# Start-up schedule of the first block: one more weight chunk prepared before the main loop, and a third staging buffer for the first x1 evacuations

A Trainium2 kernel in raw Bass, reviewed for correctness before it was run.

## The reference

~~~python
import numpy as np
import jax
import jax.numpy as jnp
def _softmax(x, axis=-1):
    return jax.nn.softmax(x, axis=axis)
def _gelu(x):
    return jax.nn.gelu(x, approximate=True)
def _silu(x):
    return jax.nn.silu(x)
def _sigmoid(x):
    return jax.nn.sigmoid(x)
def _layernorm(x, axis=-1, eps=1e-05):
    m = jnp.mean(x, axis=axis, keepdims=True)
    v = jnp.var(x, axis=axis, keepdims=True)
    return (x - m) / jnp.sqrt(v + eps)
def _scatter_add(tgt, idx, src, axis=0):
    return tgt.at[idx].add(src)
def _segment_sum(src, seg, n):
    return jax.ops.segment_sum(src, seg, n)
kernel_name = 'mk_adaln_ffn_d1_seqx_r4_ce48df'
def setup_inputs(seed: int=0):
    np.random.seed(seed)
    _w = jnp.asarray
    def _rec_inputs():
        import jax
        import jax.numpy as jnp
        _rk = jax.random.key(seed)
        x = -8.015e-05 + 0.9999 * jax.random.normal(jax.random.fold_in(_rk, 1), (64, 64, 512), jnp.float32)
        _lenS = 64 - jax.random.randint(jax.random.fold_in(_rk, 7), (64,), 0, max(1, 64 // 4) + 1, jnp.int32)
        _lenS2 = 64 - jax.random.randint(jax.random.fold_in(_rk, 8), (64,), 0, max(1, 64 // 4) + 1, jnp.int32)
        cond_1024 = 0.00191187 + 0.999416 * jax.random.normal(jax.random.fold_in(_rk, 11), (64, 256), jnp.float32)
        return (x, cond_1024)
    x, cond_1024 = _rec_inputs()
    def _L0_cond_setup():
        import jax, jax.numpy as jnp
        import numpy as np
        B, N, V_DIM, Q_DIM = (64, 100, 512, 256)
        key = jax.random.key(seed)
        k1, k2, k3, k4 = jax.random.split(key, 4)
        v = jax.random.normal(k1, (B, N, V_DIM), dtype=jnp.float32)
        q = jax.random.normal(k2, (B, Q_DIM), dtype=jnp.float32)
        W3 = jax.random.normal(k3, (Q_DIM, V_DIM), dtype=jnp.float32) * (1.0 / np.sqrt(Q_DIM))
        b3 = jnp.zeros((V_DIM,), dtype=jnp.float32)
        W2 = jax.random.normal(k4, (V_DIM, V_DIM), dtype=jnp.float32) * (1.0 / np.sqrt(V_DIM))
        b2 = jnp.zeros((V_DIM,), dtype=jnp.float32)
        return {'v': v, 'q': q, 'W3': W3, 'b3': b3, 'W2': W2, 'b2': b2}
    _L0_cond_all = _L0_cond_setup()
    _L0_cond_in = {k: v for k, v in _L0_cond_all.items() if k in ('W3', 'b3', 'W2', 'b2')}
    del _L0_cond_all
    def _L0_ffn_setup():
        import jax, jax.numpy as jnp
        import numpy as np
        BLOCK = 64
        def dequant4bit(q, scale):
            return (q.astype(jnp.float32) - 7.5) * jnp.repeat(scale, BLOCK, axis=1)
        key = jax.random.key(seed)
        ks = jax.random.split(key, 11)
        B, S, D, H, R = (4, 512, 512, 2048, 16)
        return {'x1': jax.random.normal(ks[0], (B, S, D), jnp.float32), 'w_up_q': jax.random.randint(ks[1], (H, D), 0, 16, dtype=jnp.int32), 'w_up_scale': jax.random.uniform(ks[2], (H, D // BLOCK), jnp.float32) * 0.02, 'b_up': jax.random.normal(ks[3], (H,), jnp.float32) * 0.01, 'w_up_lora_a': jax.random.normal(ks[4], (D, R), jnp.float32) * 0.02, 'w_up_lora_b': jax.random.normal(ks[5], (R, H), jnp.float32) * 0.02, 'w_down_q': jax.random.randint(ks[6], (D, H), 0, 16, dtype=jnp.int32), 'w_down_scale': jax.random.uniform(ks[7], (D, H // BLOCK), jnp.float32) * 0.02, 'b_down': jax.random.normal(ks[8], (D,), jnp.float32) * 0.01, 'w_down_lora_a': jax.random.normal(ks[9], (H, R), jnp.float32) * 0.02, 'w_down_lora_b': jax.random.normal(ks[10], (R, D), jnp.float32) * 0.02}
    _L0_ffn_all = _L0_ffn_setup()
    _L0_ffn_in = {k: v for k, v in _L0_ffn_all.items() if k in ('w_up_q', 'w_up_scale', 'b_up', 'w_up_lora_a', 'w_up_lora_b', 'w_down_q', 'w_down_scale', 'b_down', 'w_down_lora_a', 'w_down_lora_b')}
    del _L0_ffn_all
    return {'x': x, 'cond_1024': cond_1024, 'L0_cond_W3': _L0_cond_in['W3'], 'L0_cond_b3': _L0_cond_in['b3'], 'L0_cond_W2': _L0_cond_in['W2'], 'L0_cond_b2': _L0_cond_in['b2'], 'L0_ffn_w_up_q': _L0_ffn_in['w_up_q'], 'L0_ffn_w_up_scale': _L0_ffn_in['w_up_scale'], 'L0_ffn_b_up': _L0_ffn_in['b_up'], 'L0_ffn_w_up_lora_a': _L0_ffn_in['w_up_lora_a'], 'L0_ffn_w_up_lora_b': _L0_ffn_in['w_up_lora_b'], 'L0_ffn_w_down_q': _L0_ffn_in['w_down_q'], 'L0_ffn_w_down_scale': _L0_ffn_in['w_down_scale'], 'L0_ffn_b_down': _L0_ffn_in['b_down'], 'L0_ffn_w_down_lora_a': _L0_ffn_in['w_down_lora_a'], 'L0_ffn_w_down_lora_b': _L0_ffn_in['w_down_lora_b']}
def reference(x, cond_1024, L0_cond_W3, L0_cond_b3, L0_cond_W2, L0_cond_b2, L0_ffn_w_up_q, L0_ffn_w_up_scale, L0_ffn_b_up, L0_ffn_w_up_lora_a, L0_ffn_w_up_lora_b, L0_ffn_w_down_q, L0_ffn_w_down_scale, L0_ffn_b_down, L0_ffn_w_down_lora_a, L0_ffn_w_down_lora_b):
    import jax
    import jax.numpy as jnp
    def _L0_cond_ref(v, q, W3, b3, W2, b2):
        import jax, jax.numpy as jnp
        import numpy as np
        B, N, V_DIM, Q_DIM = (64, 100, 512, 256)
        q_emb = jax.nn.relu(q @ W3 + b3)
        n = v.shape[1]
        v_sum = jnp.sum(v, axis=1, keepdims=True)
        x = (n * v + v_sum) * q_emb[:, None, :]
        return jax.nn.relu(x @ W2 + b2)
    def _L0_ffn_ref(x1, w_up_q, w_up_scale, b_up, w_up_lora_a, w_up_lora_b, w_down_q, w_down_scale, b_down, w_down_lora_a, w_down_lora_b):
        import jax, jax.numpy as jnp
        import numpy as np
        BLOCK = 64
        def dequant4bit(q, scale):
            return (q.astype(jnp.float32) - 7.5) * jnp.repeat(scale, BLOCK, axis=1)
        w_up = dequant4bit(w_up_q, w_up_scale).T
        y1 = x1 @ w_up + b_up + x1 @ w_up_lora_a @ w_up_lora_b
        x2 = jax.nn.relu(y1)
        w_down = dequant4bit(w_down_q, w_down_scale).T
        y2 = x2 @ w_down + b_down + x2 @ w_down_lora_a @ w_down_lora_b
        return y2
    x = x + _L0_ffn_ref(_L0_cond_ref(x, cond_1024, L0_cond_W3, L0_cond_b3, L0_cond_W2, L0_cond_b2), L0_ffn_w_up_q, L0_ffn_w_up_scale, L0_ffn_b_up, L0_ffn_w_up_lora_a, L0_ffn_w_up_lora_b, L0_ffn_w_down_q, L0_ffn_w_down_scale, L0_ffn_b_down, L0_ffn_w_down_lora_a, L0_ffn_w_down_lora_b)
    return x
_drawn_inputs = setup_inputs
def setup_inputs(seed=0):
    import zlib
    import numpy as np
    out = dict(_drawn_inputs(seed))
    spreads = {'L0_cond_b3': (0.0, 0.1), 'L0_cond_b2': (0.0, 2.0)}
    factors = {'L0_ffn_b_up': 200.0, 'L0_ffn_b_down': 200.0}
    for name, (base, spread) in spreads.items():
        noise = np.random.default_rng([zlib.crc32(name.encode()), seed]).standard_normal(out[name].shape)
        drawn = base * np.exp(spread * noise) if base else spread * noise
        out[name] = jnp.asarray(drawn.astype(out[name].dtype))
    for name, factor in factors.items():
        out[name] = (out[name] * factor).astype(out[name].dtype)
    return out
~~~

## The kernel before

This version passed the check below.

~~~python
from contextlib import ExitStack
import concourse.bass as bass
from concourse import mybir
P = 128
QUAD = 32
BANK = 512
PARTS = 3
ALU = mybir.AluOpType
ACT = mybir.ActivationFunctionType
AXIS_X = mybir.AxisListType.X
F32 = mybir.dt.float32
F32R = mybir.dt.float32r
I32 = mybir.dt.int32
def adaln_ffn(nc, x, cond, w3, w2, biases, q_up, q_down, narrow, records, out):
    BLOCKS, _, KD, ROWS = x.shape
    KC, BATCH = cond.shape[1], cond.shape[2]
    D = KD * P
    NH = q_up.shape[1]
    SEQ = 64
    PER_BLOCK = ROWS // SEQ
    ZERO_POINT = 7.5
    X2_SLOTS, XM_SLOTS, FULL_SLOTS = 3, 2, 2
    LAG = 2
    HELD = NH - LAG
    EVACS = NH + KD
    GROUPS = [(0, 2), (2, 4), (4, 8), (8, 12), (12, NH)]
    ONE, PAIR, DOWN = range(3)
    pairs = [(PAIR, t, half) for t in range(2, NH, 2) for half in range(2)]
    downs = [(DOWN, t) for t in range(NH)]
    CHUNKS = [(ONE, 0), (ONE, 1)] + pairs[:2]
    for n in range(NH):
        CHUNKS += downs[n:n + 1] + pairs[n + 2:n + 3]
    UP_NEEDS = [1 + max(e for e, c in enumerate(CHUNKS) if c[0] != DOWN and c[1] == (t if t < 2 else t - t % 2))
                for t in range(NH)]
    DOWN_NEEDS = [1 + CHUNKS.index((DOWN, t)) for t in range(NH)]
    PRODUCTS = []
    for t in range(NH):
        PRODUCTS += [("up", t)] + [("down", t - LAG)] * (t >= LAG)
    AHEAD, DOUBLE = 2, 2
    MADE_AFTER = [[e for e in ([AHEAD + 2 * i, AHEAD + 2 * i + 1] if i < DOUBLE else [AHEAD + DOUBLE + i])
                   if e < len(CHUNKS)] for i in range(len(PRODUCTS))]
    assert ROWS == BANK and BLOCKS >= 3 and KD == 4 and sum(map(len, MADE_AFTER)) == len(CHUNKS) - AHEAD
    SUM_AFTER = [("up", 4 + 2 * k) for k in range(KD)]
    SHIFT_AFTER = [("down", 4 + 2 * k - LAG) for k in range(KD)]
    MODULATE_AFTER = [("up", 5 + 2 * k) for k in range(KD)]
    SPLIT_AFTER = [("up", NH - XM_SLOTS + k) for k in range(XM_SLOTS)]
    def records_needed(e):
        last = CHUNKS[e][1] + (CHUNKS[e][0] == PAIR)
        return next(g for g, (a, b) in enumerate(GROUPS) if a <= last < b) + 1
    with ExitStack() as ctx:
        base = (nc.sbuf_base + 63) // 64 * 64
        size = {}
        place = {}
        at = base
        for name, count in [
            ("w_up_hi", NH * D), ("w_up_lo", NH * D), ("w_down_hi", NH * D), ("w_down_lo", NH * D),
            ("w2_hi", KD * D), ("w2_lo", KD * D), ("x_in", KD * ROWS), ("res", KD * ROWS),
            ("xm_hi", XM_SLOTS * ROWS), ("xm_lo", XM_SLOTS * ROWS), ("x1_hi", KD * ROWS), ("x1_lo", KD * ROWS),
            ("x2_hi", X2_SLOTS * ROWS), ("x2_lo", X2_SLOTS * ROWS), ("full", FULL_SLOTS * ROWS),
            ("gate", KD * BATCH), ("sums", KD * PER_BLOCK), ("biases", biases.shape[1]), ("narrow", 3 * D),
        ]:
            place[name] = at
            at += (4 * count + 31) // 32 * 32
        ctx.enter_context(nc.sbuf_tensor("arena", [P, (at - nc.sbuf_base + 3) // 4 + 8], F32))
        def sb(name, shape, dt, over=None, skip=0):
            return nc.alloc_sbuf_tensor_at(name, shape, dt, offset=place[over or name] + skip)
        w_up_hi = sb("w_up_hi", [P, NH, KD, P], F32R)
        w_up_lo = sb("w_up_lo", [P, NH, KD, P], F32R)
        w_down_hi = sb("w_down_hi", [P, NH, D], F32R)
        w_down_lo = sb("w_down_lo", [P, NH, D], F32R)
        w2_hi = sb("w2_hi", [P, KD, D], F32R)
        w2_lo = sb("w2_lo", [P, KD, D], F32R)
        x_in = sb("x_in", [P, KD, ROWS], F32)
        res = sb("res", [P, KD, ROWS], F32)
        xm_hi = sb("xm_hi", [P, XM_SLOTS, ROWS], F32R)
        xm_lo = sb("xm_lo", [P, XM_SLOTS, ROWS], F32R)
        x1_hi = sb("x1_hi", [P, KD, ROWS], F32R)
        x1_lo = sb("x1_lo", [P, KD, ROWS], F32R)
        x2_hi = sb("x2_hi", [P, X2_SLOTS, ROWS], F32R)
        x2_lo = sb("x2_lo", [P, X2_SLOTS, ROWS], F32R)
        full = sb("full", [P, FULL_SLOTS, ROWS], F32)
        gate = sb("gate", [P, KD, BATCH], F32)
        sums = sb("sums", [P, KD, PER_BLOCK], F32)
        bias = sb("biases", [P, biases.shape[1]], F32)
        b_up, b_down = bias[:, 0:NH], bias[:, NH:NH + KD]
        b2, b3 = bias[:, NH + KD:NH + 2 * KD], bias[:, NH + 2 * KD:NH + 3 * KD]
        narrow_r = sb("narrow", [P, 3, D], F32R)
        lora_up, scale_down, lora_down = narrow_r[:, 0, :], narrow_r[:, 1, :], narrow_r[:, 2, :]
        codes_up = sb("codes_up", [P, NH, D], I32, over="w_up_lo")
        codes_down = sb("codes_down", [P, NH, D], I32, over="w_down_lo")
        REC = 3 * P
        REC_SKIP = 4 * NH * (D - REC)
        raw_narrow = sb("raw_narrow", [P, 4, D], F32, over="w_up_hi")
        raw_records = sb("raw_records", [P, NH, REC], F32, over="w_up_hi", skip=REC_SKIP)
        record = sb("record", [P, NH, REC], F32R, over="w_down_hi", skip=REC_SKIP)
        raw_w2 = sb("raw_w2", [P, KD, D], F32, over="w_down_hi")
        assert 4 * 4 * D <= REC_SKIP
        weight = sb("weight", [P, 2, D], F32, over="res")
        expand_up = sb("expand_up", [P, D], F32R, over="res", skip=2 * 4 * D)
        raw_w3 = sb("raw_w3", [P, KC, D], F32, over="x2_hi")
        raw_cond = sb("raw_cond", [P, KC, BATCH], F32, over="x2_lo")
        acc = [ctx.enter_context(nc.psum_tensor(f"acc{m}", [P, BANK], F32)) for m in range(KD)]
        up_ps = [ctx.enter_context(nc.psum_tensor(f"up_ps{m}", [P, BANK], F32)) for m in range(2)]
        scale_ps = ctx.enter_context(nc.psum_tensor("scale_ps", [P, BANK], F32))
        lora_ps = ctx.enter_context(nc.psum_tensor("lora_ps", [P, BANK], F32))
        w2_ps = [up_ps[0], up_ps[1], scale_ps, lora_ps]
        def sem(name):
            return ctx.enter_context(nc.semaphore(name))
        cond_loaded, bias_loaded, narrow_loaded = sem("cond_loaded"), sem("bias_loaded"), sem("narrow_loaded")
        w2_loaded = [sem(f"w2_loaded{k}") for k in range(KD)]
        record_loaded = [sem(f"record_loaded{g}") for g in range(len(GROUPS))]
        codes_loaded = [sem(f"codes_loaded{g}") for g in range(len(GROUPS))]
        x_loaded = [sem(f"x_loaded{k}") for k in range(KD)]
        res_loaded, out_stored = sem("res_loaded"), sem("out_stored")
        w2_cast, w2_split = sem("w2_cast"), sem("w2_split")
        narrow_cast, lora_up_split, lora_down_split, scale_down_split = (
            sem("narrow_cast"), sem("lora_up_split"), sem("lora_down_split"), sem("scale_down_split"))
        record_cast, record_split = sem("record_cast"), sem("record_split")
        gate_ready, gate_done = sem("gate_ready"), sem("gate_done")
        table_loaded = sem("table_loaded")
        scale_ready, lora_ready = sem("scale_ready"), sem("lora_ready")
        dequant_done, weight_full, weight_hi, weight_ready = (
            sem("dequant_done"), sem("weight_full"), sem("weight_hi"), sem("weight_ready"))
        summed, shifted, modulated = sem("summed"), sem("shifted"), sem("modulated")
        xm_hi_done, xm_split = sem("xm_hi_done"), sem("xm_split")
        w2_step_done = sem("w2_step_done")
        product_ready, relu_done, act_split = sem("product_ready"), sem("relu_done"), sem("act_split")
        act_hi_done = sem("act_hi_done")
        x1_even_hi, x1_odd_hi = sem("x1_even_hi"), sem("x1_odd_hi")
        down_done = sem("down_done")
        acc_done, out_ready = sem("acc_done"), sem("out_ready")
        codes_up4 = codes_up[:].rearrange("p t (k h) -> p t k h", h=P)
        def part_of(e, up_weights, down_weights):
            form, t = CHUNKS[e][:2]
            if form == DOWN:
                return down_weights[:, t, :]
            if form == ONE:
                return up_weights[:, t].rearrange("p k h -> p (k h)")
            half = CHUNKS[e][2]
            return up_weights[:, t:t + 2, 2 * half:2 * half + 2, :].rearrange("p t k h -> p t (k h)")
        def like(e, bank):
            return bank[:].rearrange("p (t c) -> p t c", t=2) if CHUNKS[e][0] == PAIR else bank[:]
        def scratch(e):
            return like(e, weight[:, e % 2, :])
        block = ctx.enter_context(nc.Block())
        @block.sync
        def _(sp):
            def load_x(b):
                for k in range(KD):
                    sp.dma_start(x_in[:, k, :], x[b, :, k, :]).then_inc(x_loaded[k], 16)
            def load_res(b):
                sp.dma_start(res[:], x[b]).then_inc(res_loaded, 16)
            def store(b):
                for m in range(KD):
                    sp.wait_ge(out_ready, b * KD + m + 1)
                    sp.dma_start(out[b, :, m, :], res[:, m, :]).then_inc(out_stored, 16)
            def load_group(g):
                a, b = GROUPS[g]
                sp.dma_start(raw_records[:, a:b, :], records[:, a:b, :]).then_inc(record_loaded[g], 16)
            def load_codes(g):
                a, b = GROUPS[g]
                sp.dma_start(codes_up[:, a:b, :], q_up[:, a:b, :]).then_inc(codes_loaded[g], 16)
                sp.dma_start(codes_down[:, a:b, :], q_down[:, a:b, :]).then_inc(codes_loaded[g], 16)
            for k in range(KD):
                sp.dma_start(x_in[:, k, :], x[0, :, k, :]).then_inc(x_loaded[k], 16)
                if k == 0:
                    sp.dma_start(raw_w3[:], w3[:]).then_inc(cond_loaded, 16)
                if k < KD - 1:
                    sp.dma_start(raw_w2[:, k, :], w2[:, k, :]).then_inc(w2_loaded[k], 16)
            sp.dma_start(raw_narrow[:], narrow[:]).then_inc(narrow_loaded, 16)
            load_group(0)
            sp.dma_start(raw_w2[:, KD - 1, :], w2[:, KD - 1, :]).then_inc(w2_loaded[KD - 1], 16)
            load_codes(0)
            for g in range(1, len(GROUPS)):
                load_group(g)
                load_codes(g)
            sp.wait_ge(xm_split, KD)
            load_x(1)
            sp.wait_ge(weight_ready, len(CHUNKS))
            load_res(0)
            store(0)
            with sp.Fori(1, BLOCKS - 1) as b:
                sp.wait_ge(xm_split, b * KD + KD)
                load_x(b + 1)
                sp.wait_ge(out_stored, b * (16 * KD))
                load_res(b)
                store(b)
            sp.wait_ge(out_stored, (BLOCKS - 1) * (16 * KD))
            load_res(BLOCKS - 1)
            store(BLOCKS - 1)
            sp.wait_ge(out_stored, BLOCKS * 16 * KD)
        @block.scalar
        def _(act):
            def relu_tile(source, bias_col, n, slot, hi, hi_done=act_hi_done):
                whole = full[:, slot % FULL_SLOTS, :]
                act.wait_ge(product_ready, n + 1)
                if not (isinstance(n, int) and n < FULL_SLOTS):
                    act.wait_ge(act_split, n - FULL_SLOTS + 1)
                act.activation(whole, source, ACT.Relu, bias=bias_col).then_inc(relu_done, 1)
                if hi is not None:
                    act.wait_ge(relu_done, n + 1)
                    act.copy(hi, whole).then_inc(hi_done, 1)
            def weight_high(e):
                act.wait_ge(weight_full, e + 1)
                act.copy(part_of(e, w_up_hi, w_down_hi), scratch(e)).then_inc(weight_hi, 1)
            def cast_records(g):
                a, b = GROUPS[g]
                act.wait_ge(record_loaded[g], 16)
                act.copy(record[:, a:b, :], raw_records[:, a:b, :]).then_inc(record_cast, 1)
            act.dma_start(raw_cond[:], cond[:]).then_inc(cond_loaded, 16)
            act.dma_start(bias[:], biases[:]).then_inc(bias_loaded, 16)
            act.wait_ge(bias_loaded, 16)
            act.activation(sums[:, 0, 0:KD], b3, ACT.Relu).then_inc(table_loaded, 1)
            act.wait_ge(gate_ready, 1)
            act.activation(gate[:, 0, :], w2_ps[0][:, 0:BATCH], ACT.Relu, bias=b3[:, 0:1]).then_inc(gate_done, 1)
            for k in range(KD):
                if k > 0:
                    act.wait_ge(gate_ready, k + 1)
                    act.activation(gate[:, k, :], w2_ps[k][:, 0:BATCH], ACT.Relu, bias=b3[:, k:k + 1]).then_inc(gate_done, 1)
                if k < KD - 1:
                    act.wait_ge(w2_loaded[k], 16)
                    act.copy(w2_hi[:, k, :], raw_w2[:, k, :]).then_inc(w2_cast, 1)
            act.wait_ge(narrow_loaded, 16)
            act.copy(expand_up[:], raw_narrow[:, 0, :]).then_inc(narrow_cast, 1)
            act.copy(lora_up, raw_narrow[:, 1, :]).then_inc(narrow_cast, 1)
            cast_records(0)
            act.wait_ge(w2_loaded[KD - 1], 16)
            act.copy(w2_hi[:, KD - 1, :], raw_w2[:, KD - 1, :]).then_inc(w2_cast, 1)
            act.copy(narrow_r[:, 1:3, :], raw_narrow[:, 2:4, :]).then_inc(narrow_cast, 1)
            cast_records(1)
            for m in range(KD):
                relu_tile(acc[m][:], b2[:, m:m + 1], m, m, x1_hi[:, m, :] if m % 2 == 0 else None, x1_even_hi)
                if m == 0:
                    weight_high(0)
            cast_records(2)
            weight_high(1)
            def body(b, first, last):
                for i, (kind, j) in enumerate(PRODUCTS):
                    if kind == "up":
                        if j >= X2_SLOTS:
                            act.wait_ge(down_done, b * (NH - 1) + (j - X2_SLOTS + 1))
                        relu_tile(up_ps[j % 2][:], b_up[:, j:j + 1], b * EVACS + (KD + j), j, x2_hi[:, j % X2_SLOTS, :])
                    if first:
                        for e in MADE_AFTER[i]:
                            weight_high(e)
                        if i in (2, 4):
                            cast_records(2 + i // 2)
                if not last:
                    for m in range(KD):
                        relu_tile(w2_ps[m][:], b2[:, m:m + 1], b * EVACS + (KD + NH + m), m, x1_hi[:, m, :])
            body(0, True, False)
            with act.Fori(1, BLOCKS - 1) as b:
                body(b, False, False)
            body(BLOCKS - 1, False, True)
        @block.gpsimd
        def _(pool):
            def low_of_w2(k):
                pool.wait_ge(w2_cast, k + 1)
                pool.tensor_tensor(w2_lo[:, k, :], raw_w2[:, k, :], w2_hi[:, k, :].bitcast(F32),
                                   ALU.subtract).then_inc(w2_split, 1)
            def low_of_records(g):
                a, b = GROUPS[g]
                dest = record[2 * QUAD:P, a:b, P:REC]
                pool.wait_ge(record_cast, g + 1)
                pool.tensor_tensor(dest, raw_records[2 * QUAD:P, a:b, P:REC], dest.bitcast(F32),
                                   ALU.subtract).then_inc(record_split, 1)
            for k in range(KD - 1):
                low_of_w2(k)
            pool.wait_ge(w2_split, KD - 1)
            low_of_records(0)
            pool.wait_ge(record_split, 1)
            low_of_w2(KD - 1)
            pool.wait_ge(w2_split, KD)
            pool.wait_ge(narrow_cast, 3)
            pool.tensor_tensor(scale_down[2 * QUAD:P, :], raw_narrow[2 * QUAD:P, 2, :],
                               scale_down[2 * QUAD:P, :].bitcast(F32), ALU.subtract).then_inc(scale_down_split, 1)
            pool.wait_ge(scale_down_split, 1)
            for n, q in enumerate((1, 3)):
                rows = slice(q * QUAD, (q + 1) * QUAD)
                pool.tensor_tensor(lora_down[rows, :], raw_narrow[rows, 3, :], lora_down[rows, :].bitcast(F32),
                                   ALU.subtract).then_inc(lora_down_split, 1)
                pool.wait_ge(lora_down_split, n + 1)
            for g in range(1, len(GROUPS)):
                low_of_records(g)
        @block.vector
        def _(dve):
            def batches(k):
                return x_in[:, k, :].rearrange("p (b n) -> p b n", n=SEQ)
            def sum_up(k, b):
                dve.wait_ge(x_loaded[k], b * 16 + 16)
                dve.tensor_reduce(sums[:, k, :], batches(k), AXIS_X, ALU.add).then_inc(summed, 1)
            def shift(k, b):
                dve.wait_ge(summed, b * KD + (k + 1))
                dve.scalar_tensor_tensor(out=batches(k), in0=batches(k), scalar=float(SEQ),
                                         in1=sums[:, k, :].unsqueeze(2).to_broadcast([P, PER_BLOCK, SEQ]),
                                         op0=ALU.mult, op1=ALU.add).then_inc(shifted, 1)
            def modulate(k, b):
                dve.wait_ge(shifted, b * KD + (k + 1))
                if isinstance(b, int) and b == 0:
                    dve.wait_ge(gate_done, k + 1)
                g = gate[:, k, bass.ds(b * PER_BLOCK, PER_BLOCK)]
                dve.tensor_tensor(batches(k), batches(k), g.unsqueeze(2).to_broadcast([P, PER_BLOCK, SEQ]),
                                  ALU.mult).then_inc(modulated, 1)
            def split_xm(k, b):
                s = k % XM_SLOTS
                dve.wait_ge(modulated, b * KD + (k + 1))
                if k >= XM_SLOTS:
                    dve.wait_ge(w2_step_done, b * (KD - XM_SLOTS) + (k - XM_SLOTS + 1))
                dve.tensor_copy(xm_hi[:, s, :], x_in[:, k, :]).then_inc(xm_hi_done, 1)
                dve.wait_ge(xm_hi_done, b * KD + (k + 1))
                dve.tensor_tensor(xm_lo[:, s, :], x_in[:, k, :], xm_hi[:, s, :].bitcast(F32),
                                  ALU.subtract).then_inc(xm_split, 1)
            def low_of_act(hi, lo, n, slot, hi_done=act_hi_done, before=KD):
                dve.wait_ge(hi_done, n - before + 1)
                dve.tensor_tensor(lo, full[:, slot % FULL_SLOTS, :], hi.bitcast(F32), ALU.subtract).then_inc(act_split, 1)
            def dequantize(e):
                group = records_needed(e) - 1
                if e == 0 or group != records_needed(e - 1) - 1:
                    dve.wait_ge(codes_loaded[group], 32)
                dve.wait_ge(scale_ready, e + 1)
                if e >= 2:
                    dve.wait_ge(weight_ready, e - 1)
                dve.scalar_tensor_tensor(out=scratch(e), in0=part_of(e, codes_up4, codes_down), scalar=-ZERO_POINT,
                                         in1=like(e, scale_ps), op0=ALU.add, op1=ALU.mult).then_inc(dequant_done, 1)
                dve.wait_ge(dequant_done, e + 1)
                dve.wait_ge(lora_ready, e + 1)
                dve.tensor_tensor(scratch(e), scratch(e), like(e, lora_ps), ALU.add).then_inc(weight_full, 1)
            def weight_low(e):
                dve.wait_ge(weight_hi, e + 1)
                dve.tensor_tensor(part_of(e, w_up_lo, w_down_lo), scratch(e),
                                  part_of(e, w_up_hi, w_down_hi).bitcast(F32), ALU.subtract).then_inc(weight_ready, 1)
            dve.wait_ge(table_loaded, 1)
            for k in range(KD):
                if k == KD - 1:
                    dve.wait_ge(narrow_cast, 2)
                    for q in (1, 3):
                        rows = slice(q * QUAD, (q + 1) * QUAD)
                        dve.tensor_tensor(lora_up[rows, :], raw_narrow[rows, 1, :], lora_up[rows, :].bitcast(F32),
                                          ALU.subtract).then_inc(lora_up_split, 1)
                sum_up(k, 0)
                shift(k, 0)
                modulate(k, 0)
                split_xm(k, 0)
            dequantize(0)
            for m in range(KD):
                if m % 2 == 1:
                    dve.wait_ge(relu_done, m + 1)
                    dve.tensor_copy(x1_hi[:, m, :], full[:, m % FULL_SLOTS, :]).then_inc(x1_odd_hi, 1)
                low_of_act(x1_hi[:, m, :], x1_lo[:, m, :], m, m, (x1_even_hi, x1_odd_hi)[m % 2], m - m // 2)
                if m == 0:
                    weight_low(0)
            dequantize(1)
            weight_low(1)
            def body(b, first, last):
                for i, (kind, j) in enumerate(PRODUCTS):
                    made = MADE_AFTER[i] if first else []
                    for e in made:
                        dequantize(e)
                        if e != made[-1]:
                            weight_low(e)
                    if kind == "up":
                        s = j % X2_SLOTS
                        low_of_act(x2_hi[:, s, :], x2_lo[:, s, :], b * EVACS + (KD + j), j)
                    for e in made[-1:]:
                        weight_low(e)
                    if not last and (kind, j) in SUM_AFTER:
                        sum_up(SUM_AFTER.index((kind, j)), b + 1)
                    if not last and (kind, j) in SHIFT_AFTER:
                        shift(SHIFT_AFTER.index((kind, j)), b + 1)
                    if not last and (kind, j) in MODULATE_AFTER:
                        modulate(MODULATE_AFTER.index((kind, j)), b + 1)
                    if not last and (kind, j) in SPLIT_AFTER:
                        split_xm(SPLIT_AFTER.index((kind, j)), b + 1)
                if not last:
                    for k in range(XM_SLOTS, KD):
                        split_xm(k, b + 1)
                    for m in range(KD):
                        low_of_act(x1_hi[:, m, :], x1_lo[:, m, :], b * EVACS + (KD + NH + m), m)
                dve.wait_ge(res_loaded, b * 16 + 16)
                for m in range(KD):
                    dve.wait_ge(acc_done, b * KD + (m + 1))
                    dve.scalar_tensor_tensor(out=res[:, m, :], in0=acc[m][:], scalar=b_down[:, m:m + 1],
                                             in1=res[:, m, :], op0=ALU.add, op1=ALU.add).then_inc(out_ready, 1)
            body(0, True, False)
            with dve.Fori(1, BLOCKS - 1) as b:
                body(b, False, False)
            body(BLOCKS - 1, False, True)
        @block.tensor
        def _(pe):
            def three_passes(dest, w_hi, w_lo, a_hi, a_lo, start, stop):
                pe.matmul(dest, w_hi, a_hi, start=start, stop=False)
                pe.matmul(dest, w_hi, a_lo, start=False, stop=False)
                return pe.matmul(dest, w_lo, a_hi, start=False, stop=stop)
            def w2_step(k, b, banks):
                s = k % XM_SLOTS
                pe.wait_ge(xm_split, b * KD + (k + 1))
                for m in range(KD):
                    cols = slice(m * P, (m + 1) * P)
                    mm = three_passes(banks[m][:], w2_hi[:, k, cols], w2_lo[:, k, cols], xm_hi[:, s, :], xm_lo[:, s, :],
                                      k == 0, k == KD - 1)
                    if k == KD - 1:
                        mm.then_inc(product_ready, 1)
                if k < KD - XM_SLOTS:
                    mm.then_inc(w2_step_done, 1)
            def expand(e):
                form, t = CHUNKS[e][:2]
                if e == 0 or records_needed(e) > records_needed(e - 1):
                    pe.wait_ge(record_split, records_needed(e))
                if CHUNKS[e] == (DOWN, 0):
                    pe.wait_ge(scale_down_split, 1)
                    pe.wait_ge(lora_down_split, 2)
                count = 1 + (form == PAIR)
                rows = record[:, t, 0:P]
                scale_up, wide = (record[:, t:t + count, i * P:(i + 1) * P] for i in (1, 2))
                for bank, still, moving, still_down, moving_down, freed, made in (
                        (scale_ps, expand_up, scale_up, rows, scale_down, dequant_done, scale_ready),
                        (lora_ps, lora_up, wide, record[:, t, 2 * P:3 * P], lora_down, weight_full, lora_ready)):
                    if e >= 1:
                        pe.wait_ge(freed, e)
                    if form == DOWN:
                        mm = pe.matmul(bank[:], still_down, moving_down, start=True, stop=True)
                    else:
                        ks = range(KD) if form == ONE else range(2 * CHUNKS[e][2], 2 * CHUNKS[e][2] + 2)
                        dest = bank[:].rearrange("p (t k h) -> p t k h", t=count, h=P)
                        for n, k in enumerate(ks):
                            mm = pe.matmul(dest[:, :, n, :], still[:, k * P:(k + 1) * P], moving, start=True, stop=True)
                    mm.then_inc(made, 1)
            def up(j, b, first):
                if j == 0:
                    pe.wait_ge(act_split, b * EVACS + KD)
                if j >= 2:
                    pe.wait_ge(relu_done, b * EVACS + (KD + j - 1))
                if first:
                    pe.wait_ge(weight_ready, UP_NEEDS[j])
                for k in range(KD):
                    mm = three_passes(up_ps[j % 2][:], w_up_hi[:, j, k, :], w_up_lo[:, j, k, :],
                                      x1_hi[:, k, :], x1_lo[:, k, :], k == 0, k == KD - 1)
                mm.then_inc(product_ready, 1)
            def down(j, b, first):
                s = j % X2_SLOTS
                pe.wait_ge(act_split, b * EVACS + (KD + j + 1))
                if first:
                    pe.wait_ge(weight_ready, DOWN_NEEDS[j])
                for m in range(KD):
                    if j == 0 and not first:
                        pe.wait_ge(out_ready, b * KD + (m + 1 - KD))
                    cols = slice(m * P, (m + 1) * P)
                    mm = three_passes(acc[m][:], w_down_hi[:, j, cols], w_down_lo[:, j, cols],
                                      x2_hi[:, s, :], x2_lo[:, s, :], j == 0, j == NH - 1)
                    if j == NH - 1:
                        mm.then_inc(acc_done, 1)
                if j < NH - 1:
                    mm.then_inc(down_done, 1)
            def body(b, first, last):
                for i, (kind, j) in enumerate(PRODUCTS):
                    (up if kind == "up" else down)(j, b, first)
                    for e in MADE_AFTER[i] if first else []:
                        expand(e)
                if not last:
                    pe.wait_ge(relu_done, b * EVACS + (KD + NH))
                    for k in range(KD):
                        w2_step(k, b + 1, w2_ps)
                for j in range(HELD, NH):
                    down(j, b, first)
            pe.wait_ge(cond_loaded, 32)
            for m in range(KD):
                for k in range(KC):
                    mm = pe.matmul(w2_ps[m][:, 0:BATCH], raw_w3[:, k, m * P:(m + 1) * P], raw_cond[:, k, :],
                                   start=(k == 0), stop=(k == KC - 1))
                mm.then_inc(gate_ready, 1)
            for k in range(KD):
                pe.wait_ge(w2_split, k + 1)
                w2_step(k, 0, acc)
                if k == KD - 2:
                    pe.wait_ge(gate_done, KD)
                    pe.wait_ge(lora_up_split, 2)
                    expand(0)
            expand(1)
            body(0, True, False)
            with pe.Fori(1, BLOCKS - 1) as b:
                body(b, False, False)
            body(BLOCKS - 1, False, True)
def kernel(**inputs):
    import numpy as np
    import concourse.bacc as bacc
    from concourse.bass_utils import run_bass_kernel_spmd
    a = {k.replace("L0_", ""): np.asarray(v) for k, v in inputs.items()}
    batch, seq, d = a["x"].shape
    hidden = a["ffn_w_up_q"].shape[0]
    kd, nh, nk = d // P, hidden // P, a["cond_W3"].shape[0] // P
    blocks = batch * seq // BANK
    rank = a["ffn_w_up_lora_a"].shape[1]
    group = hidden // a["ffn_w_down_scale"].shape[1]
    def tiles(w):
        return w.reshape(-1, P, w.shape[1]).transpose(1, 0, 2)
    def column(b):
        return b.reshape(-1, P).T
    def by_quadrant(w, quadrants, first):
        out = np.zeros((P, w.shape[1]), np.float32)
        for q in quadrants:
            out[q * QUAD + first:q * QUAD + first + w.shape[0]] = w
        return out
    every, high_low = range(4), (0, 2)
    feature_group = np.arange(hidden) // group
    expander = by_quadrant((np.arange(QUAD)[:, None] == feature_group[None, :]).astype(np.float32), high_low, 0)
    scale_up = by_quadrant(a["ffn_w_up_scale"].T, high_low, 0)
    wide = by_quadrant(a["ffn_w_up_lora_b"], every, 0)
    for q in every:
        wide[q * QUAD + rank:q * QUAD + 2 * rank] = a["ffn_w_down_lora_a"].T
    records = np.stack([w.reshape(P, nh, P) for w in (expander, scale_up, wide)], 2).reshape(P, nh, 3 * P)
    narrow = np.stack([expander[:, :d], by_quadrant(a["ffn_w_up_lora_a"].T, every, 0),
                       by_quadrant(a["ffn_w_down_scale"].T, high_low, 0),
                       by_quadrant(a["ffn_w_down_lora_b"], every, rank)], 1)
    arrays = {
        "x": a["x"].reshape(blocks, BANK, kd, P).transpose(0, 3, 2, 1),
        "cond": tiles(a["cond_1024"].T),
        "w3": tiles(a["cond_W3"]),
        "w2": tiles(a["cond_W2"]),
        "biases": np.concatenate([column(a[n]) for n in ("ffn_b_up", "ffn_b_down", "cond_b2", "cond_b3")], 1),
        "q_up": a["ffn_w_up_q"].reshape(nh, P, kd, P).transpose(3, 0, 2, 1).reshape(P, nh, d),
        "q_down": a["ffn_w_down_q"].reshape(d, nh, P).transpose(2, 1, 0),
        "narrow": narrow,
        "records": records,
    }
    nc = bacc.Bacc("TRN2", target_bir_lowering=False, num_devices=1)
    sent, args = {}, []
    for name, value in arrays.items():
        value = np.ascontiguousarray(value)
        sent[f"in_{name}"] = value
        args.append(nc.dram_tensor(f"in_{name}", value.shape, mybir.dt.from_np(value.dtype), kind="ExternalInput").ap())
    shape = (blocks, P, kd, BANK)
    args.append(nc.dram_tensor("out", shape, F32, kind="ExternalOutput").ap())
    adaln_ffn(nc, *args)
    got = run_bass_kernel_spmd(nc, [sent], core_ids=[0]).results[0]["out"]
    return np.ascontiguousarray(got.reshape(shape).transpose(0, 3, 2, 1)).reshape(batch, seq, d)
~~~

## The change

The change shortens the start-up phase, where weights are still being dequantized. The first four x1 evacuations get a third staging buffer, `full_spare`, placed in the unused last quarter of `res`. The Scalar engine can then run three Relu tiles without waiting for the Vector engine, and chunk 0's high and low halves move behind the four evacuations. Chunk 2 is now expanded, dequantized and split before `body(0, ...)`, so the first product is followed by one chunk instead of two.

~~~diff
--- before.py
+++ after.py
@@ -35,10 +35,10 @@
     DOWN_NEEDS = [1 + CHUNKS.index((DOWN, t)) for t in range(NH)]
     PRODUCTS = []
     for t in range(NH):
         PRODUCTS += [("up", t)] + [("down", t - LAG)] * (t >= LAG)
-    AHEAD, DOUBLE = 2, 2
-    MADE_AFTER = [[e for e in ([AHEAD + 2 * i, AHEAD + 2 * i + 1] if i < DOUBLE else [AHEAD + DOUBLE + i])
+    AHEAD = 3
+    MADE_AFTER = [[e for e in ([AHEAD + i] if i < 1 else [AHEAD + 1, AHEAD + 2] if i == 1 else [AHEAD + 1 + i])
                    if e < len(CHUNKS)] for i in range(len(PRODUCTS))]
     assert ROWS == BANK and BLOCKS >= 3 and KD == 4 and sum(map(len, MADE_AFTER)) == len(CHUNKS) - AHEAD
     SUM_AFTER = [("up", 4 + 2 * k) for k in range(KD)]
     SHIFT_AFTER = [("down", 4 + 2 * k - LAG) for k in range(KD)]
@@ -96,8 +96,10 @@
         raw_w2 = sb("raw_w2", [P, KD, D], F32, over="w_down_hi")
         assert 4 * 4 * D <= REC_SKIP
         weight = sb("weight", [P, 2, D], F32, over="res")
         expand_up = sb("expand_up", [P, D], F32R, over="res", skip=2 * 4 * D)
+        full_spare = sb("full_spare", [P, ROWS], F32, over="res", skip=3 * 4 * D)
+        full0 = [full[:, 0, :], full[:, 1, :], full_spare[:], full[:, 0, :]]
         raw_w3 = sb("raw_w3", [P, KC, D], F32, over="x2_hi")
         raw_cond = sb("raw_cond", [P, KC, BATCH], F32, over="x2_lo")
         acc = [ctx.enter_context(nc.psum_tensor(f"acc{m}", [P, BANK], F32)) for m in range(KD)]
         up_ps = [ctx.enter_context(nc.psum_tensor(f"up_ps{m}", [P, BANK], F32)) for m in range(2)]
@@ -190,13 +192,12 @@
             store(BLOCKS - 1)
             sp.wait_ge(out_stored, BLOCKS * 16 * KD)
         @block.scalar
         def _(act):
-            def relu_tile(source, bias_col, n, slot, hi, hi_done=act_hi_done):
-                whole = full[:, slot % FULL_SLOTS, :]
+            def relu_tile(source, bias_col, n, whole, hi, hi_done=act_hi_done, before=FULL_SLOTS):
                 act.wait_ge(product_ready, n + 1)
-                if not (isinstance(n, int) and n < FULL_SLOTS):
-                    act.wait_ge(act_split, n - FULL_SLOTS + 1)
+                if before:
+                    act.wait_ge(act_split, n - before + 1)
                 act.activation(whole, source, ACT.Relu, bias=bias_col).then_inc(relu_done, 1)
                 if hi is not None:
                     act.wait_ge(relu_done, n + 1)
                     act.copy(hi, whole).then_inc(hi_done, 1)
@@ -228,27 +229,29 @@
             act.copy(w2_hi[:, KD - 1, :], raw_w2[:, KD - 1, :]).then_inc(w2_cast, 1)
             act.copy(narrow_r[:, 1:3, :], raw_narrow[:, 2:4, :]).then_inc(narrow_cast, 1)
             cast_records(1)
             for m in range(KD):
-                relu_tile(acc[m][:], b2[:, m:m + 1], m, m, x1_hi[:, m, :] if m % 2 == 0 else None, x1_even_hi)
-                if m == 0:
-                    weight_high(0)
+                relu_tile(acc[m][:], b2[:, m:m + 1], m, full0[m], x1_hi[:, m, :] if m % 2 == 0 else None, x1_even_hi,
+                          KD - 1 if m == KD - 1 else 0)
+            weight_high(0)
             cast_records(2)
             weight_high(1)
+            weight_high(2)
             def body(b, first, last):
                 for i, (kind, j) in enumerate(PRODUCTS):
                     if kind == "up":
                         if j >= X2_SLOTS:
                             act.wait_ge(down_done, b * (NH - 1) + (j - X2_SLOTS + 1))
-                        relu_tile(up_ps[j % 2][:], b_up[:, j:j + 1], b * EVACS + (KD + j), j, x2_hi[:, j % X2_SLOTS, :])
+                        relu_tile(up_ps[j % 2][:], b_up[:, j:j + 1], b * EVACS + (KD + j), full[:, j % FULL_SLOTS, :], x2_hi[:, j % X2_SLOTS, :])
                     if first:
                         for e in MADE_AFTER[i]:
                             weight_high(e)
                         if i in (2, 4):
                             cast_records(2 + i // 2)
                 if not last:
                     for m in range(KD):
-                        relu_tile(w2_ps[m][:], b2[:, m:m + 1], b * EVACS + (KD + NH + m), m, x1_hi[:, m, :])
+                        relu_tile(w2_ps[m][:], b2[:, m:m + 1], b * EVACS + (KD + NH + m),
+                                  full[:, m % FULL_SLOTS, :], x1_hi[:, m, :])
             body(0, True, False)
             with act.Fori(1, BLOCKS - 1) as b:
                 body(b, False, False)
             body(BLOCKS - 1, False, True)
@@ -309,11 +312,11 @@
                 dve.tensor_copy(xm_hi[:, s, :], x_in[:, k, :]).then_inc(xm_hi_done, 1)
                 dve.wait_ge(xm_hi_done, b * KD + (k + 1))
                 dve.tensor_tensor(xm_lo[:, s, :], x_in[:, k, :], xm_hi[:, s, :].bitcast(F32),
                                   ALU.subtract).then_inc(xm_split, 1)
-            def low_of_act(hi, lo, n, slot, hi_done=act_hi_done, before=KD):
+            def low_of_act(hi, lo, n, whole, hi_done=act_hi_done, before=KD):
                 dve.wait_ge(hi_done, n - before + 1)
-                dve.tensor_tensor(lo, full[:, slot % FULL_SLOTS, :], hi.bitcast(F32), ALU.subtract).then_inc(act_split, 1)
+                dve.tensor_tensor(lo, whole, hi.bitcast(F32), ALU.subtract).then_inc(act_split, 1)
             def dequantize(e):
                 group = records_needed(e) - 1
                 if e == 0 or group != records_needed(e - 1) - 1:
                     dve.wait_ge(codes_loaded[group], 32)
@@ -344,14 +347,15 @@
             dequantize(0)
             for m in range(KD):
                 if m % 2 == 1:
                     dve.wait_ge(relu_done, m + 1)
-                    dve.tensor_copy(x1_hi[:, m, :], full[:, m % FULL_SLOTS, :]).then_inc(x1_odd_hi, 1)
-                low_of_act(x1_hi[:, m, :], x1_lo[:, m, :], m, m, (x1_even_hi, x1_odd_hi)[m % 2], m - m // 2)
-                if m == 0:
-                    weight_low(0)
+                    dve.tensor_copy(x1_hi[:, m, :], full0[m]).then_inc(x1_odd_hi, 1)
+                low_of_act(x1_hi[:, m, :], x1_lo[:, m, :], m, full0[m], (x1_even_hi, x1_odd_hi)[m % 2], m - m // 2)
+            weight_low(0)
             dequantize(1)
             weight_low(1)
+            dequantize(2)
+            weight_low(2)
             def body(b, first, last):
                 for i, (kind, j) in enumerate(PRODUCTS):
                     made = MADE_AFTER[i] if first else []
                     for e in made:
@@ -359,9 +363,9 @@
                         if e != made[-1]:
                             weight_low(e)
                     if kind == "up":
                         s = j % X2_SLOTS
-                        low_of_act(x2_hi[:, s, :], x2_lo[:, s, :], b * EVACS + (KD + j), j)
+                        low_of_act(x2_hi[:, s, :], x2_lo[:, s, :], b * EVACS + (KD + j), full[:, j % FULL_SLOTS, :])
                     for e in made[-1:]:
                         weight_low(e)
                     if not last and (kind, j) in SUM_AFTER:
                         sum_up(SUM_AFTER.index((kind, j)), b + 1)
@@ -374,9 +378,9 @@
                 if not last:
                     for k in range(XM_SLOTS, KD):
                         split_xm(k, b + 1)
                     for m in range(KD):
-                        low_of_act(x1_hi[:, m, :], x1_lo[:, m, :], b * EVACS + (KD + NH + m), m)
+                        low_of_act(x1_hi[:, m, :], x1_lo[:, m, :], b * EVACS + (KD + NH + m), full[:, m % FULL_SLOTS, :])
                 dve.wait_ge(res_loaded, b * 16 + 16)
                 for m in range(KD):
                     dve.wait_ge(acc_done, b * KD + (m + 1))
                     dve.scalar_tensor_tensor(out=res[:, m, :], in0=acc[m][:], scalar=b_down[:, m:m + 1],
@@ -475,8 +479,9 @@
                     pe.wait_ge(gate_done, KD)
                     pe.wait_ge(lora_up_split, 2)
                     expand(0)
             expand(1)
+            expand(2)
             body(0, True, False)
             with pe.Fori(1, BLOCKS - 1) as b:
                 body(b, False, False)
             body(BLOCKS - 1, False, True)
~~~

## The check

The check is the build for the chip, then a run in the instruction-level simulator with its race detector on. The run must end, and the outputs must be finite and agree with the reference within bounds. The ways it can end:

A. it passes
B. a data race: two accesses to the same memory (SBUF, PSUM or DRAM) that nothing orders, a PSUM bank conflict among them
C. a semaphore race: a wait that different increments can meet, or an increment or clear that is not ordered with a wait and can change what the wait sees
D. deadlock or hang: instructions wait on each other for ever, whether the build finds the cycle, the simulator stops, or the run times out
E. NaN or inf turns up in an output or on the way
F. wrong values: finite, but they differ from the reference by more than the check allows
G. a read of memory that was never written or still holds another tile's data, or an access out of bounds
H. the build refuses the kernel: no space, an operand or instruction that the hardware rules do not allow, or a check of the builder such as low-precision accumulation
I. the chip stops the program with an error

## The review, before the run

With these shapes BLOCKS=8, KD=4, NH=16, EVACS=20, and there are 32 chunks and 30 products.

**Schedule arithmetic.** `MADE_AFTER` is now [3], [4,5], then [4+i] for i=2..27. That is 1+2+26 = 29 = 32-3, so the assert holds and chunks 0, 1 and 2 are made before the body. Scalar, Vector and Tensor all add exactly chunk 2 there. From i=1 on, the table equals the old one. `UP_NEEDS` for up2 is 4, and chunk 3 follows up0. down0 needs 5, and chunk 4 follows up1. No product waits for a chunk issued behind it.

**Deadlock before the body.**
- The Tensor queue runs all `w2_step`s, `expand(1)`, `expand(2)`, then up0.
- `expand(2)` needs `record_split` 2, `dequant_done` 2 and `weight_full` 2.
- `cast_records(1)` precedes the evacuations on Scalar, so Pool can reach `low_of_records(1)`.
- Vector runs the four splits, `weight_low(0)`, `dequantize(1)`, `weight_low(1)`, `dequantize(2)`. Scalar runs `weight_high` 0, 1, 2 in the same order.
- `dequantize(2)` waits for `weight_ready` 1, which `weight_low(0)` has already given. No cycle was found.

**Staging buffers, the least trusted place.** `full0` maps m=0..3 to slot 0, slot 1, spare, slot 0.
- m=3 overwrites slot 0 after `act_split` ≥ 3-3+1 = 1. That is m=0's low split, which itself waited for m=0's high copy.
- up0 also uses slot 0. Its own wait is `act_split` ≥ 4-2+1 = 3, which does not cover m=3's readers (increment 4). Its other wait closes the gap. `act.wait_ge(product_ready, n + 1)` asks for 5, and `up(0)` issues that only after `pe.wait_ge(act_split, b * EVACS + KD)`, which is 4. The order exists through the Tensor engine.
- up1 writes slot 1 after `act_split` 4, and its last reader was m=1.
- Later trips alternate slots 0 and 1 as before. The next x1 group's m=0 has n=b*20+20 and waits for b*20+19, which covers j=14 in slot 0.

**`full_spare` over `res`.** `weight` takes bytes 0..4095, `expand_up` 4096..6143 and the spare 6144..8191, so they do not overlap. `load_res(0)` waits for `weight_ready` 32. The spare's readers finish before `act_split` 3. Tensor's wait for 4 precedes the later expansions, which lead to `scale_ready` 32 and then `weight_ready` 32. The load is ordered after those reads.

**Earlier write of chunk 2.** `weight_high(2)` writes `w_up_hi` tiles 2 and 3, which lie over `raw_narrow` rows 2 and 3. Pool reads those rows for `scale_down` and `lora_down`. Pool waits for `scale_down_split` 1 and `lora_down_split` 2 before `low_of_records(1)`. `expand(2)` waits for that call's `record_split` 2. The chain `scale_ready` → `weight_full` 3 then puts the write after the reads. `raw_records` starts at byte 8192, beyond tile 3.

**Scratch and PSUM.** `scratch(2)` reuses `weight` slot 0 after `weight_ready` 1, which follows `weight_hi` 1. `scale_ps` and `lora_ps` are rewritten only after `dequant_done` and `weight_full`. This gives the same-bank ordering that the Trainium skill's page "PSUM — Partial Sum Buffer" asks for.

**Counters.** In the prologue, the waits on `x1_even_hi` are 1 and 2 for m=0 and m=2. Those on `x1_odd_hi` are 1 and 2 for m=1 and m=3. `act_hi_done` rises by 20 per non-final block, matching n-KD+1. Each changed compute semaphore has one incrementing engine.

**Removed waits.** Scalar no longer sees `act_split` 2 at m=3. The next Scalar writes are `weight_high(0)` and `cast_records(2)`. The first is guarded by `weight_full`, and the second goes to record bytes nobody has used yet.

**Safe by inspection.** Every call to `relu_tile` and `low_of_act` matches its new signature. No SBUF space is added. The spare is written before it is read. The arithmetic is unchanged, so the numerics match the version that passed.

Chances: A 93%, B 3%, C 0.5%, D 1.5%, E 0.3%, F 0.7%, G 0.4%, H 0.5%, I 0.1%.

Forecast: A

## The result

The version passed the check.

## Why

The shapes give NH=16, KD=4, EVACS=20 and D=ROWS=512. The pass shows that no race, hang or wrong value was found. The orderings below come from the code, and no run with one of them removed is shown.

**Slot 0 at the fourth evacuation.** `full0` gives m=3 the same buffer as m=0.
- The argument `KD - 1 if m == KD - 1 else 0` makes the Scalar engine wait for `act_split` 3-3+1 = 1.
- That count is m=0's subtraction, which first waited for `x1_even_hi` 1, the Scalar copy. Both readers are finished.
- Passing KD would have asked for count 0. The Relu could then overwrite slot 0 while m=0's subtraction on the Vector engine still reads it (not run).

**Slot 0 at up0 of block 0.** The Scalar wait asks for `act_split` 4-2+1 = 3, but m=3's subtraction is count 4.
- In later blocks 3 past the block base is enough, because m=2 is then the last x1 tile in slot 0. In block 0 it is one short.
- `pe.wait_ge(act_split, b * EVACS + KD)` closes the gap. up0's `product_ready` can only follow count 4, and the Relu waits for that `product_ready`.

**The spare buffer.** In `res`, `weight` takes bytes 0 to 4095, `expand_up` 4096 to 6143 and `full_spare` 6144 to 8191.
- A skip of `2 * 4 * D` would have put the Relu result over `expand_up`, which `expand(1)` and `expand(2)` still read (not run).
- `load_res(0)` overwrites the whole region after `weight_ready` 32. The Tensor engine waits for `act_split` 4 before the expansions in the body, and those expansions lead to that count.

**Chunk 2 made early.** It is `(PAIR, 2, 0)`, so it writes parts of `w_up_hi` tiles 2 and 3, which lie over `raw_narrow` rows 2 and 3.
- Pool reads those rows before `low_of_records(1)`, and waits for `scale_down_split` 1 and `lora_down_split` 2 in between.
- `expand(2)` waits for `record_split` 2, which that call supplies. The Scalar write follows through `scale_ready` and `weight_full` 3.
- Its low half goes into `w_up_lo`, over the codes it was made from. `weight_low(2)` waits for `weight_hi` 3, which follows the read of those codes, and both use the same `part_of` slice.

**Matching counts.** Tensor, Vector and Scalar each add chunk 2 once before the body, and `MADE_AFTER` then supplies 29 chunks from chunk 3 on.
- Suppose `expand(2)` had been left out (not run). In code order the Vector engine stands at `dequantize(2)`, waiting for `scale_ready` 3. The Tensor engine, after up0, comes to `expand(3)`, which would give that count but first waits for `dequant_done` 3. Each would wait for the other.

**Moved work on chunk 0.** `weight_high(0)` and `weight_low(0)` both moved behind the four evacuations, on both engines. The evacuations wait for the products of the fourth `w2_step`, for `act_split` 1 and for one another's `relu_done`, `x1_even_hi` and `x1_odd_hi` counts, and for nothing from chunk 0's split, so neither engine waits for something behind itself.

The numerics do not change: the same products, splits and sums are formed, only at other times. The evidence does not show how close the outputs lie to the bounds, nor whether the start-up became shorter.

## On a chip

No chip run is shown, so timing and the rounding of `F32R` copies and matmuls on hardware stay open. The Trainium skill's "PSUM — Partial Sum Buffer" says that two engines in one bank and quadrant at once raise an error and can return wrong data; by the code, the waits on `dequant_done` and `weight_full` before the new `expand(2)`, and those on `scale_ready` and `lora_ready` before its results are read, keep it clear of that.

## The review in hindsight

The forecast was right. The deciding step was at the place the review trusted least. It put up0's own wait at `act_split` 3, saw that this "does not cover m=3's readers (increment 4)", and looked further until the Tensor engine's wait for 4, passed on through `product_ready`, supplied the order. Stopping at the local wait would have produced a false race.

The second sound step was to ask what lies under the tiles that chunk 2 now writes earlier. That turned up `raw_narrow` rows 2 and 3, and the review then followed `record_split` to the write.

One real gap is that the review treats the early write into `w_up_hi` but not the one into `w_up_lo`, which shares its bytes with `codes_up`. The order holds by `weight_hi` 3 and the shared `part_of` slice, so the outcome is unaffected, but the check belonged beside the other.

## What to carry to other kernels

When a change adds a staging buffer for only some trips, list the last user of each slot for the first trip and for later trips separately, since a wait that fits one may be a count short in the other. Before calling that a race, follow the other waits of the same instruction through the engines that feed them. When work moves earlier, look at every buffer placed over the bytes it writes, and count that each engine that takes part in that work gained the same piece of it in the same order.
